# A change to a kernel

A Trainium2 kernel in Tile. Each change is traced through the code before it is run; then its result is given, and at the end why.

## The inputs

The reference program's inputs, by name, type and shape:

~~~text
x: float32 [8, 256, 256]
ctx_1024: float32 [8, 120, 256]
L0_attn_Wq: float32 [256, 1024]
L0_attn_Wk: float32 [256, 1024]
L0_attn_Wv: float32 [256, 1024]
L0_attn_Wo: float32 [1024, 256]
L0_attn_bo: float32 [256]
L0_xattn_Wq: float32 [256, 256]
L0_xattn_Wk: float32 [256, 256]
L0_xattn_Wv: float32 [256, 256]
L0_xattn_gru_wih: float32 [768, 256]
L0_xattn_gru_whh: float32 [768, 256]
L0_xattn_gru_bih: float32 [768]
L0_xattn_gru_bhh: float32 [768]
L0_xattn_slot_norm_w: float32 [256]
L0_xattn_input_norm_w: float32 [256]
L0_ffn_gate_w: float32 [256, 8]
L0_ffn_gate_b: float32 [8]
L0_ffn_sh_w1: float32 [256, 1024]
L0_ffn_sh_b1: float32 [1024]
L0_ffn_sh_w2: float32 [1024, 256]
L0_ffn_sh_b2: float32 [256]
L0_ffn_ew1: float32 [8, 256, 1024]
L0_ffn_eb1: float32 [8, 1024]
L0_ffn_ew2: float32 [8, 1024, 256]
L0_ffn_eb2: float32 [8, 256]
~~~

## The kernel

This version passes the check below. Parts that the changes do not touch are left out, as marked.

~~~python
from contextlib import ExitStack
from functools import partial
import concourse.bass as bass
import concourse.tile as tile
from concourse import mybir
from concourse.bass import ds, ts
from concourse.masks import make_identity
from concourse._compat import with_exitstack
F32 = mybir.dt.float32
I32 = mybir.dt.int32
U16 = mybir.dt.uint16
AF = mybir.ActivationFunctionType
ALU = mybir.AluOpType
AX = mybir.AxisListType
B, S, D = 8, 256, 256
NT = B * S
MC = 120
H, HD = 16, 64
NE, FF = 8, 1024
P = 128
DC = D // P
BLK = 512
NBLK = NT // BLK
NSUB = BLK // P
BPB = BLK // S
NPAIR = H // 2
FC = FF // P
ITERS = 3
RT = 256
NSTEP = NT // RT
NPAIRT = 2 * NT // RT
NSINGLE = (2 * NT + NE * (P - 1)) // P - 2 * NPAIRT
NTILE = NPAIRT + NSINGLE
TILES = [t for k in range(NSINGLE) for t in (2 * k, 2 * k + 1, NPAIRT + k)]
TILES += range(2 * NSINGLE, NPAIRT)
ROWS = NE * NT + RT
SHARED_FIRST = 4
DW = D + 16
LN_EPS = 1e-5
RMS_EPS = 1e-6
ATT_EPS = 1e-6
TOPK_EPS = 1e-9
NEG = -1e9
LNEXP = "natural_log_exp_and_others"
SIGTANH = "sigmoid_and_others"
@with_exitstack
def decoder_kernel(
# ... lines 48 to 65 left out
    vecs: bass.AP,
    rows: bass.AP,
    b2: bass.AP,
    out: bass.AP,
):
    nc = tc.nc
    const = ctx.enter_context(tc.tile_pool(name="const", bufs=1))
    act = ctx.enter_context(tc.tile_pool(name="act", bufs=1))
    stat = ctx.enter_context(tc.tile_pool(name="stat", bufs=4))
    pools = {}
    def big(name):
        return pools["big"].tile([P, 2, 512], F32, tag="big", name=name)
    def bank(name):
        return pools["bk"].tile([P, 512], F32, tag="bk", name=name)
    flip = [0]
    def evac(dst, src):
        flip[0] ^= 1
        if flip[0]:
            nc.vector.tensor_copy(dst, src)
        else:
            nc.scalar.copy(dst, src)
    XW = [act.tile([P, NSUB, DW], F32, tag=f"X{i}", name=f"X{i}") for i in range(NBLK)]
    X = [t[:, :, 0:D] for t in XW]
    XT = [act.tile([P, DC, BLK], F32, tag=f"XT{i}", name=f"XT{i}") for i in range(NBLK)]
    def load_x(i):
        nc.sync.dma_start(X[i], x[ts(i, BLK), :].rearrange("(n p) d -> p n d", p=P))
    ident = const.tile([P, P], F32, name="ident")
    make_identity(nc, ident)
    ones = const.tile([P, P], F32, name="ones")
    nc.vector.memset(ones, 1.0)
    eps_ln = const.tile([P, 1], F32, name="eps_ln")
    nc.vector.memset(eps_ln, LN_EPS)
    eps_rms = const.tile([P, 1], F32, name="eps_rms")
    nc.vector.memset(eps_rms, RMS_EPS)
    eps_att = const.tile([P, 1], F32, name="eps_att")
    nc.vector.memset(eps_att, ATT_EPS)
    def power(dst, src, exponent, **kw):
        nc.scalar.activation(dst, src, AF.Ln, **kw)
        nc.scalar.activation(dst, dst, AF.Exp, scale=exponent)
    mask = const.tile([P, 384], F32, name="mask")
    nc.vector.memset(mask, 0.0)
    for c0 in (0, 256):
        nc.gpsimd.affine_select(
            out=mask[:, c0 : c0 + P],
            in_=mask[:, c0 : c0 + P],
            compare_op=ALU.is_ge,
            fill=NEG,
            base=0,
            pattern=[[-1, P]],
            channel_multiplier=1,
        )
    rank = const.tile([P, NE], F32, name="rank")
    nc.gpsimd.iota(
        rank, pattern=[[-1, NE]], base=NE, channel_multiplier=0, allow_small_or_imprecise_dtypes=True
    )
    xd = tc.dram_tile([ROWS, DW], F32, name="xd")
    yd = tc.dram_tile([2 * (NT + 1), D], F32, name="yd")
    for i in range(NBLK):
        nc.gpsimd.memset(XW[i][:, :, D:DW], 0.0)
        nc.gpsimd.iota(
            XW[i][:, :, D],
            pattern=[[2 * P, NSUB]],
            base=2 * (i * BLK + 1),
            channel_multiplier=2,
            allow_small_or_imprecise_dtypes=True,
        )
    for h in range(2):
        nc.sync.dma_start(
            X[0][:, ts(h, NSUB // 2), :], x[ts(h, BLK // 2), :].rearrange("(n p) d -> p n d", p=P)
        )
    vec_sb = const.tile([P, vecs.shape[1]], F32, name="vec_sb")
    bo_sb = const.tile([P, D], F32, name="bo_sb")
    gate_sb = const.tile([P, DC, NE], F32, name="gate_sb")
# ... lines 139 to 144 left out
    xwq_sb = const.tile([P, DC, D], F32, name="xwq_sb")
    xwk_sb = const.tile([P, DC, D], F32, name="xwk_sb")
    xwv_sb = const.tile([P, DC, D], F32, name="xwv_sb")
    wih_sb = const.tile([P, DC, 3 * D], F32, name="wih_sb")
    whh_sb = const.tile([P, DC, 3 * D], F32, name="whh_sb")
    def load_stage2():
        for t, w in ((xwk_sb, xwk), (xwq_sb, xwq), (xwv_sb, xwv), (wih_sb, wihT), (whh_sb, whhT), (gate_sb, gate_w)):
            nc.sync.dma_start(t, w.rearrange("(c p) o -> p c o", p=P))
    cs = ctx.enter_context(tc.tile_pool(name="cs", bufs=1, side="right"))
    c_sb = cs.tile([MC, B, D], F32, name="c_sb")
    cr = cs.tile([MC, B], F32, name="cr")
    def context_normed(j):
        if 0 <= j < B:
            csq = cs.tile([MC, D], F32, tag="csq", name=f"csq_{j}")
            nc.scalar.activation(csq, c_sb[:, j, :], AF.Square, accum_out=cr[:, j : j + 1])
        if j == B:
            power(cr, cr, -0.5, bias=eps_rms[:MC], scale=1.0 / D)
        b = j - B - 1
        if 0 <= b < B:
            nc.gpsimd.tensor_tensor(
                c_sb[:, b, :], c_sb[:, b, :], cr[:, b : b + 1].to_broadcast([MC, D]), ALU.mult
            )
    def load_shared():
        w1_sb = sh.tile([P, DC, FF], F32, name="sh1")
        w2_sb = sh.tile([P, FC, D], F32, name="sh2")
        nc.sync.dma_start(w1_sb, sh_w1.rearrange("(c p) f -> p c f", p=P))
        nc.sync.dma_start(w2_sb, sh_w2.rearrange("(c p) d -> p c d", p=P))
        return w1_sb, w2_sb
    def to_feature_major(i):
        for dc in range(DC):
            pt = bank(f"xt_{i}_{dc}")
            for n in range(NSUB):
                nc.tensor.transpose(pt[:, ts(n, P)], X[i][:, n, ts(dc, P)], ident)
            evac(XT[i][:, dc, :], pt)
    def moments(x, mv=None, parts=None):
        if mv is None:
            mv = stat.tile([P, NSUB, 2], F32, tag="mv", name="mv")
        for n in range(x.shape[1]) if parts is None else parts:
            st = stat.tile([P, 6], F32, tag="bnst", name="bnst")
            nc.vector.bn_stats(st, x[:, n, :])
            nc.vector.bn_aggr(mv[:, n, :], st)
        return mv
    def root(x, mv):
        k = x.shape[1]
        rstd = stat.tile([P, NSUB], F32, tag="rstd", name="rstd")[:, 0:k]
        step = stat.tile([P, NSUB], F32, tag="step", name="step")[:, 0:k]
        power(rstd, mv[:, 0:k, 1], -0.5, bias=eps_ln)
        nc.vector.scalar_tensor_tensor(step, mv[:, 0:k, 1], LN_EPS, rstd, ALU.add, ALU.mult)
        nc.vector.scalar_tensor_tensor(step, step, -0.5, rstd, ALU.mult, ALU.mult)
        nc.vector.scalar_tensor_tensor(rstd, step, 1.5, rstd, ALU.add, ALU.mult)
        return rstd
    def scaled(x, mv, rstd, parts):
        for n in parts:
            nc.vector.tensor_scalar(
                x[:, n, :], x[:, n, :], mv[:, n, 0:1], rstd[:, n : n + 1], ALU.subtract, ALU.mult
            )
    def normalize(x, mv):
        scaled(x, mv, root(x, mv), range(x.shape[1]))
    MV = {}
    def layernorm(x):
        normalize(x, moments(x))
    ctx.enter_context(tc.manual_schedule(engines={mybir.EngineType.PE, mybir.EngineType.Activation}))
    with (
        tc.tile_pool(name="a1", bufs=1) as a1,
        tc.tile_pool(name="a2", bufs=2) as a2,
        tc.tile_pool(name="a4", bufs=4) as a4,
        tc.manual_schedule(engines={mybir.EngineType.DVE, mybir.EngineType.Pool}),
    ):
        psum1 = ExitStack()
        ps_s = psum1.enter_context(tc.tile_pool(name="ps_s", bufs=3, space=bass.MemoryType.PSUM))
        ps_o = psum1.enter_context(tc.tile_pool(name="ps_o", bufs=2, space=bass.MemoryType.PSUM))
        ps_m = psum1.enter_context(tc.tile_pool(name="ps_m", bufs=3, space=bass.MemoryType.PSUM))
        pools["bk"] = ps_m
        wq_sb = a1.tile([P, DC, H * HD], F32, name="wq_sb")
        wk_sb = a1.tile([P, DC, H * HD], F32, name="wk_sb")
        wv_sb = a1.tile([P, DC, H * HD], F32, name="wv_sb")
        wo_sb = a1.tile([P, NPAIR, D], F32, name="wo_sb")
# ... lines 222 to 234 left out
        V = [None] * NBLK
        OT = [None] * NBLK
        steps = [(i, pr, bi) for i in range(NBLK) for pr in range(NPAIR) for bi in range(BPB)]
        live = {}
        def project(g, which):
            i, pr = divmod(g, NPAIR)
            w = (wq_sb, wk_sb)[which]
            pq = bank(f"pq_{g}_{which}")
            for dc in range(DC):
                nc.tensor.matmul(pq, w[:, dc, ts(pr, P)], XT[i][:, dc, :], start=dc == 0, stop=dc == DC - 1)
            t = a4.tile([P, BLK], F32, tag=f"qk{which}", name=f"qk_{g}_{which}")
            nc.vector.tensor_copy(t, pq)
            qk[g, which] = t
        def values(i, n, hf):
            if V[i] is None:
                V[i] = a2.tile([P, NSUB, H * HD], F32, tag="v", name=f"v_{i}")
            pv = bank(f"pv_{i}_{n}_{hf}")
            for dc in range(DC):
                nc.tensor.matmul(
                    pv, XT[i][:, dc, ts(n, P)], wv_sb[:, dc, ts(hf, 512)], start=dc == 0, stop=dc == DC - 1
                )
            nc.vector.tensor_copy(V[i][:, n, ts(hf, 512)], pv)
        def scores(k):
            i, pr, bi = steps[k]
            g = i * NPAIR + pr
            qT, kT = qk[g, 0], qk[g, 1]
            t0 = bi * S
            pp = [ps_s.tile([P, 512], F32, tag="pp", name=f"pp_{k}_{h}") for h in range(2)]
            rows2 = [slice(h * HD, (h + 1) * HD) for h in range(2)]
            for h, r in enumerate(rows2):
                nc.tensor.matmul(pp[h][:, 0:P], qT[r, ds(t0, P)], kT[r, ds(t0, P)], start=True, stop=True)
            for h, r in enumerate(rows2):
                nc.tensor.matmul(pp[h][:, P:384], qT[r, ds(t0 + P, P)], kT[r, ds(t0, S)], start=True, stop=True)
            live[k] = pp
        seg = (slice(0, P), slice(P, 384))
        def least(k):
            pp = live.pop(k)
            sc = a4.tile([P, 2, 384], F32, tag="sc", name=f"sc_{k}")
            nmax = stat.tile([P, 2, 2], F32, tag="nmax", name="nmax")
            for h in range(2):
                for t in range(2):
                    nc.vector.tensor_tensor_reduce(
                        out=sc[:, h, seg[t]],
                        in0=pp[h][:, seg[t]],
                        in1=mask[:, seg[t]],
                        scale=-(HD**-0.5),
                        scalar=3.0e38,
                        op0=ALU.add,
                        op1=ALU.min,
                        accum_out=nmax[:, t, h : h + 1],
                    )
            sums = stat.tile([P, 2, 2], F32, tag="sums", name="sums")
            for h in range(2):
                for t in range(2):
                    nc.scalar.activation(
                        sc[:, h, seg[t]],
                        sc[:, h, seg[t]],
                        AF.Exp,
                        scale=-1.0,
                        bias=nmax[:, t, h : h + 1],
                        accum_out=sums[:, t, h : h + 1],
                    )
            live[k] = sc, sums
        def weigh(k):
            sc, sums = live[k]
            nc.vector.reciprocal(sums, sums)
            for t in range(2):
                w = seg[t].stop - seg[t].start
                nc.gpsimd.tensor_tensor(
                    sc[:, :, seg[t]],
                    sc[:, :, seg[t]],
                    sums[:, t, :].unsqueeze(2).to_broadcast([P, 2, w]),
                    ALU.mult,
                )
        def split(k):
            sc, sums = live.pop(k)
            n = 2 * 384
            planes = a2.tile([P, 2, n], U16, tag="planes", name=f"planes_{k}")
            nc.scalar.copy(planes, sc.rearrange("p h c -> p (h c)").bitcast(U16).rearrange("p (n w) -> p w n", w=2))
            turned = a2.tile([P, 2 * n // P, P], U16, tag="turned", name=f"turned_{k}")
            nc.sync.dma_start_transpose(turned, planes.rearrange("p w n -> p (w n)"))
            live[k] = turned
        def joined(k):
            turned = live.pop(k)
            pT = a2.tile([P, 2, 384], F32, tag="pT", name=f"pT_{k}")
            nc.vector.tensor_copy(
                pT.rearrange("p h c -> p (h c)").bitcast(U16).rearrange("p (n w) -> p w n", w=2),
                turned.rearrange("p (w c) q -> p w (c q)", w=2),
            )
            live[k] = pT
        def attend_values(k):
            i, pr, bi = steps[k]
            pT = live.pop(k)
            if OT[i] is None:
                OT[i] = a2.tile([P, NPAIR, BLK], F32, tag="ot", name=f"ot_{i}")
            po = ps_o.tile([P, 512], F32, tag="po", name=f"po_{k}")[:, 0:S]
            for c, q0 in ((0, 0), (1, P)):
                for h in range(2):
                    nc.tensor.matmul(
                        po[ts(h, HD), q0:S],
                        V[i][:, 2 * bi + c, ts(2 * pr + h, HD)],
                        pT[:, h, 0:S] if c == 0 else pT[:, h, S:384],
                        start=c == 0,
                        stop=c == 1,
                    )
            if i + 1 < NBLK:
                nc.scalar.copy(OT[i][:, pr, ts(bi, S)], po)
            else:
                nc.vector.tensor_copy(OT[i][:, pr, ts(bi, S)], po)
        def add_bo(i):
            nc.gpsimd.tensor_tensor(X[i], X[i], bo_sb.unsqueeze(1).to_broadcast([P, NSUB, D]), ALU.add)
        def outputs(i, n):
            py = bank(f"py_{i}_{n}")[:, 0:D]
            for pr in range(NPAIR):
                nc.tensor.matmul(py, OT[i][:, pr, ts(n, P)], wo_sb[:, pr, :], start=pr == 0, stop=pr == NPAIR - 1)
            nc.vector.tensor_tensor(X[i][:, n, :], py, X[i][:, n, :], ALU.add)
            MV[i] = moments(X[i], MV.get(i), (n,))
        def between(i, j):
            nxt, prev = i + 1 < NBLK, i > 0
            if nxt and j == 0:
                to_feature_major(i + 1)
                add_bo(i + 1)
            if nxt and j in V_AT:
                values(i + 1, *divmod(V_AT.index(j), 2))
            if prev and nxt:
                if j in O_AT:
                    outputs(i - 1, O_AT.index(j))
                if j == O_AT[-1] + 1:
                    RS[i - 1] = root(X[i - 1], MV[i - 1])
                half = j - O_AT[-1] - 1
                if half in (0, 1):
                    scaled(X[i - 1], MV[i - 1], RS[i - 1], range(2 * half, 2 * half + 2))
                if j == 2 * NPAIR - 1:
                    to_feature_major(i - 1)
            if i in (1, 2):
                context_normed(2 * NPAIR * (i - 1) + j - 3)
        V_AT = (2, 3, 4, 6, 7, 8, 10, 11)
        O_AT = (1, 5, 9, 12)
        RS = {}
        ahead = 3
        idle = ps_s.tile([P, 512], F32, tag="pp", name="idle")
        def keep_running(n):
            for _ in range(n):
                nc.tensor.matmul(idle[:, 0:P], ones, ones, start=True, stop=True)
        pt0 = [bank(f"xt_0_{dc}") for dc in range(DC)]
        keep_running(8)
# ... lines 381 to 385 left out
        for dc in range(DC):
            evac(XT[0][:, dc, :], pt0[dc])
        keep_running(1)
        add_bo(0)
        for which in range(2):
            project(0, which)
        for k in range(2):
            scores(k)
            least(k)
        weigh(0)
        values(0, 0, 0)
        split(0)
        values(0, 0, 1)
        weigh(1)
        split(1)
        for which in range(2):
            project(1, which)
        scores(2)
        least(2)
        for n in range(1, NSUB):
            for hf in range(2):
                values(0, n, hf)
        project(2, 0)
        for k in range(len(steps)):
            i, j = divmod(k, 2 * NPAIR)
            if k + ahead - 1 < len(steps):
                weigh(k + ahead - 1)
            if k + ahead < len(steps):
                scores(k + ahead)
                least(k + ahead)
            if k + ahead - 1 < len(steps):
                split(k + ahead - 1)
            joined(k)
            if k + 5 < 2 * NBLK * NPAIR:
                project(*divmod(k + 5, 2))
            elif k >= len(steps) - NSUB:
                outputs(NBLK - 2, k - len(steps) + NSUB)
            between(i, j)
            attend_values(k)
        normalize(X[NBLK - 2], MV[NBLK - 2])
        for n in range(NSUB):
            outputs(NBLK - 1, n)
        normalize(X[NBLK - 1], MV[NBLK - 1])
        psum1.close()
        pools["big"] = ctx.enter_context(tc.tile_pool(name="ps_big", bufs=2, space=bass.MemoryType.PSUM))
        pools["bk"] = ctx.enter_context(tc.tile_pool(name="ps_bk", bufs=4, space=bass.MemoryType.PSUM))
    sh = ctx.enter_context(tc.tile_pool(name="sh", bufs=1, side="right"))
    fr = ctx.enter_context(tc.tile_pool(name="fr", bufs=1, side="right"))
    fr2 = ctx.enter_context(tc.tile_pool(name="fr2", bufs=2, side="right"))
    stage2 = ExitStack()
    bp = stage2.enter_context(tc.tile_pool(name="bp", bufs=1))
    b1 = stage2.enter_context(tc.tile_pool(name="b1", bufs=1))
    b2p = stage2.enter_context(tc.tile_pool(name="b2", bufs=2))
    shared = load_shared()
    zeros = b1.tile([P, DW], F32, name="zeros")
    nc.gpsimd.memset(zeros, 0.0)
    nc.sync.dma_start(
        xd.rearrange("(p r) d -> p r d", p=P), zeros.unsqueeze(1).to_broadcast([P, ROWS // P, DW])
    )
    fh = ctx.enter_context(tc.tile_pool(name="fh", bufs=2, side="right"))
    nsub_all = NBLK * NSUB
    hot1 = fr.tile([P, nsub_all, NE], F32, name="hot1")
    hot2 = fr.tile([P, nsub_all, NE], F32, name="hot2")
    wt1 = fr.tile([P, nsub_all], F32, name="wt1")
    wt2 = fr.tile([P, nsub_all], F32, name="wt2")
    slots = [fr.tile([P, nsub_all], I32, name=f"slot{j}") for j in range(2)]
    cur = fr.tile([P, nsub_all, NE], F32, name="cur")
    before = fr.tile([P, nsub_all + 1, NE], F32, name="before")
    nc.gpsimd.memset(before[:, 0, :], 0.0)
    upper = fr.tile([P, P], F32, name="upper")
    nc.gpsimd.memset(upper, 1.0)
    nc.gpsimd.affine_select(
        out=upper,
        in_=upper,
        compare_op=ALU.is_gt,
        fill=0.0,
        base=0,
        pattern=[[1, P]],
        channel_multiplier=-1,
    )
    def iota(name, pattern):
        n = 1
        for _, c in pattern:
            n *= c
        t = fr.tile([P, n], F32, name=name)
        nc.gpsimd.iota(t, pattern=pattern, base=0, channel_multiplier=0, allow_small_or_imprecise_dtypes=True)
        return t
# ... lines 473 to 475 left out
    pair_no = fr.tile([P, NTILE], F32, name="pair_no")
    pair_row = fr.tile([P, NTILE], F32, name="pair_row")
    left_no = fr.tile([P, NTILE], F32, name="left_no")
    def count(t, n, pattern, base=0):
        nc.gpsimd.iota(
            t[:, n], pattern=pattern, base=base, channel_multiplier=0, allow_small_or_imprecise_dtypes=True
        )
    two, one = slice(0, NPAIRT), slice(NPAIRT, NTILE)
    count(pair_no, two, [[1, NPAIRT]])
    count(pair_row, two, [[RT, NPAIRT]])
    for h in range(2):
        n = (NSINGLE + 1 - h) // 2
        count(pair_no, slice(NPAIRT + h, NTILE, 2), [[1, n]], NPAIRT)
    count(pair_row, one, [[P, NSINGLE]], NPAIRT * RT)
    nc.gpsimd.memset(left_no[:, two], float(NT))
    nc.gpsimd.memset(left_no[:, NPAIRT - 1 : NPAIRT], float(NSINGLE))
    count(left_no, one, [[1, NSINGLE]])
    gate_b = fr.tile([P, NE], F32, name="gate_b")
    nc.sync.dma_start(gate_b, rows[0:1, D : D + NE].to_broadcast([P, NE]))
    shared_b = fr.tile([P, D], F32, name="shared_b")
    nc.sync.dma_start(shared_b, b2[NE : NE + 1, :].to_broadcast([P, D]))
    def tt(o, a, b, op):
        nc.vector.tensor_tensor(o, a, b, op)
    pnT = b1.tile([P, DC, B, MC], F32, name="pnT")
    M = b1.tile([P, DC, B, MC], F32, name="M")
    G = b1.tile([MC, B, 3 * D], F32, name="G")
    brz = b1.tile([P, 4], F32, name="brz")
    nc.vector.tensor_tensor(brz, bih[:, 0:4], bhh[:, 0:4], ALU.add)
    AT = bp.tile([P, DC, D], F32, name="AT")
    C = bp.tile([P, DC, 3 * D], F32, name="C")
    def context_transposed():
        for dc in range(DC):
            for hf in range(2):
                pt = bank(f"pn_{dc}_{hf}")
                for k in range(4):
                    nc.tensor.transpose(pt[:, ds(k * MC, MC)], c_sb[:, 4 * hf + k, ts(dc, P)], ident[:MC, :MC])
                nc.vector.tensor_scalar(
                    pnT[:, dc, ts(hf, 4), :].rearrange("p b m -> p (b m)"),
                    pt[:, 0 : 4 * MC],
                    w_inp[:, dc : dc + 1],
                    None,
                    ALU.mult,
                )
    def weights_joined():
        for d in range(DC):
            pa = bank(f"pa_{d}")
            for o in range(DC):
                nc.tensor.matmul(pa[:, 0:D], xwk_sb[:, o, ts(d, P)], xwq_sb[:, o, :], start=o == 0, stop=o == DC - 1)
            evac(AT[:, d, :], pa[:, 0:D])
        for d in range(DC):
            pc = big(f"pc_{d}")
            for hf in range(2):
                for o in range(DC):
                    nc.tensor.matmul(
                        pc[:, hf, 0:384],
                        xwv_sb[:, o, ts(d, P)],
                        wih_sb[:, o, ts(hf, 384)],
                        start=o == 0,
                        stop=o == DC - 1,
                    )
            evac(C[:, d, :].rearrange("p (a b) -> p a b", a=2), pc[:, :, 0:384])
    def keys():
        for hf in range(2):
            for d in range(DC):
                pm = bank(f"pm_{d}_{hf}")
                for o in range(DC):
                    nc.tensor.matmul(
                        pm[:, 0 : 4 * MC],
                        AT[:, o, ts(d, P)],
                        pnT[:, o, ts(hf, 4), :].rearrange("p b m -> p (b m)"),
                        start=o == 0,
                        stop=o == DC - 1,
                    )
                nc.vector.tensor_scalar(
                    M[:, d, ts(hf, 4), :].rearrange("p b m -> p (b m)"),
                    pm[:, 0 : 4 * MC],
                    w_slot[:, d : d + 1],
                    D**-0.5,
                    ALU.mult,
                    ALU.mult,
                )
    def given(b):
        pg = big(f"pg_{b}")
        for hf in range(2):
            for o in range(DC):
                nc.tensor.matmul(
                    pg[:MC, hf, 0:384], pnT[:, o, b, :], C[:, o, ts(hf, 384)], start=o == 0, stop=o == DC - 1
                )
        evac(G[:, b, :].rearrange("p (a c) -> p a c", a=2), pg[:MC, :, 0:384])
    phases = [(it, i) for it in range(ITERS) for i in range(NBLK)]
    RR, AT_ = {}, {}
    def norms(p):
        if p >= len(phases):
            return
        it, i = phases[p]
        sq = b2p.tile([P, DC, BLK], F32, tag="sq", name=f"sq_{p}")
        nc.gpsimd.tensor_tensor(sq, XT[i], XT[i], ALU.mult)
        nc.gpsimd.tensor_tensor(sq[:, 0, :], sq[:, 0, :], sq[:, 1, :], ALU.add)
        pr = bank(f"pr_{p}")
        nc.tensor.matmul(pr[:MC, :], ones[:, :MC], sq[:, 0, :], start=True, stop=True)
        rr = b2p.tile([MC, BLK], F32, tag="rr", name=f"rr_{p}")
        power(rr, pr[:MC, :], -0.5, bias=eps_rms[:MC], scale=1.0 / D)
        RR[p] = rr
    def softmax(p):
# ... lines 580 to 583 left out
        for bi in range(BPB):
# ... lines 585 to 592 left out
        at = b2p.tile([MC, BPB, S], F32, tag="at", name=f"at_{p}", bufs=4)
        tt(at.rearrange("p a b -> p (a b)"), pz[:MC, :], RR.pop(p), ALU.mult)
        nm = stat.tile([MC, BPB], F32, tag="nm", name="nm")
        sm = stat.tile([MC, BPB], F32, tag="sm", name="sm")
        nc.vector.tensor_reduce(nm, at, AX.X, ALU.max, negate=True)
        for bi in range(BPB):
# ... lines 599 to 604 left out
    def shares(p):
        if p >= len(phases):
            return
        atf = AT_[p].rearrange("p a b -> p (a b)")
        pd = bank(f"pd_{p}")
        nc.tensor.matmul(pd[:MC, :], ones[:MC, :MC], atf, start=True, stop=True)
        den = b2p.tile([MC, BLK], F32, tag="den", name=f"den_{p}")
        power(den, pd[:MC, :], -1.0, bias=eps_att[:MC])
        tt(atf, atf, den, ALU.mult)
# ... lines 614 to 637 left out
    def phase(p, between):
        it, i = phases[p]
        sT = XT[i]
        def tmp(tag):
            return b2p.tile([P, DC, BLK], F32, tag=tag, name=f"{tag}_{p}")
# ... lines 643 to 667 left out
    def residual(i):
        for n2 in range(NSUB // 2):
            pt = bank(f"st_{i}_{n2}").rearrange("p (a b) -> p a b", b=D)
            for a in range(2):
                for dc in range(DC):
                    nc.tensor.transpose(pt[:, a, ts(dc, P)], XT[i][:, dc, ts(2 * n2 + a, P)], ident)
            tt(X[i][:, ts(n2, 2), :], pt, X[i][:, ts(n2, 2), :], ALU.add)
        MV[i] = moments(X[i])
    def norm(i):
        normalize(X[i], MV[i])
    def route(i, between):
        route_turn(i)
        between()
        route_rest(i)
    def route_turn(i):
        to_feature_major(i)
    def route_rest(i):
        shape = [P, NSUB, NE]
        def t(name):
            return fr2.tile(shape, F32, tag=name, name=f"{name}_{i}")
        def s(name):
            return fr2.tile([P, NSUB], F32, tag=name, name=f"{name}_{i}")
        def wide(a):
            return a.unsqueeze(2).to_broadcast(shape)
# ... lines 692 to 706 left out
        def best(src, k, hot, first):
            top = s(f"top{k}")
            nc.vector.tensor_reduce(top, src, AX.X, ALU.max)
            tt(hot, src, wide(top), ALU.is_equal)
            tt(hot, hot, rankb, ALU.mult)
            nc.vector.tensor_reduce(first, hot, AX.X, ALU.max)
            tt(hot, hot, wide(first), ALU.is_equal)
            return top
# ... lines 715 to 722 left out
        nc.vector.reciprocal(den, den)
        tt(wt1[:, blk], top1, den, ALU.mult)
        tt(wt2[:, blk], top2, den, ALU.mult)
        tt(cur[:, blk, :], hot1[:, blk, :], hot2[:, blk, :], ALU.add)
        for g in range(i * NSUB, (i + 1) * NSUB):
            tt(before[:, g + 1, :], before[:, g, :], cur[:, g, :], ALU.add)
    def place(i):
        blk = ts(i, NSUB)
        shape = [P, NSUB, NE]
        pc = bank(f"place_{i}")[:, 0 : NSUB * NE]
        flat = [a[:, blk, :].rearrange("p n e -> p (n e)") for a in (cur, before)]
        nc.tensor.matmul(pc, upper, flat[0], start=True, stop=False)
        nc.tensor.matmul(pc, ones, flat[1], start=False, stop=True)
        row = fr2.tile(shape, F32, tag="row", name=f"row_{i}")
        tt(
            row,
            pc.rearrange("p (n e) -> p n e", e=NE),
            first_row[:, 0:NE].unsqueeze(1).to_broadcast(shape),
            ALU.add,
        )
        for j, hot in enumerate((hot1, hot2)):
            tt(hot[:, blk, :], hot[:, blk, :], row, ALU.mult)
            at_row = fr2.tile([P, NSUB], F32, tag=f"at_row{j}", name=f"at_row{j}_{i}")
            nc.vector.tensor_reduce(at_row, hot[:, blk, :], AX.X, ALU.add)
            nc.vector.tensor_copy(slots[j][:, blk], at_row)
        for n in range(NSUB):
            for slot in slots:
                g = i * NSUB + n
                nc.gpsimd.indirect_dma_start(
                    out=xd[:, :],
                    out_offset=bass.IndirectOffsetOnAxis(ap=slot[:, g : g + 1], axis=0),
                    in_=XW[i][:, n, :],
                    in_offset=None,
                )
    tile_rank = fr.tile([P, NTILE], F32, name="tile_rank")
    def tables():
        pt = bank("total")[:, 0:NE]
        nc.tensor.matmul(pt, ones, before[:, nsub_all, :], start=True, stop=True)
        total = fr.tile([P, NE], F32, name="total")
        nc.vector.tensor_copy(total, pt)
        none = float(NE * NT)
        def steps_below(name, x):
            more = fr.tile([P, NE, NSTEP], F32, name=f"more_{name}")
            shape = [P, NE, NSTEP]
            tt(more, x.unsqueeze(2).to_broadcast(shape), steps_rt.unsqueeze(1).to_broadcast(shape), ALU.is_gt)
            num = fr.tile([P, NE], F32, name=f"num_{name}")
            nc.vector.tensor_reduce(num, more, AX.X, ALU.add)
            return num
        def ends(name, num):
            end = [fr.tile([P, NE], F32, name=f"end_{name}{k}") for k in range(2)]
            nc.vector.tensor_copy(end[0], num)
            q, step = 0, 1
            while step < NE:
                nc.vector.tensor_copy(end[1 - q][:, 0:step], end[q][:, 0:step])
                tt(end[1 - q][:, step:], end[q][:, step:], end[q][:, : NE - step], ALU.add)
                q, step = 1 - q, 2 * step
            return end[q]
        def owners(name, end, no):
            shape = [P, NTILE, NE]
            past = fr.tile(shape, F32, name=f"past_{name}")
            tt(past, end.unsqueeze(1).to_broadcast(shape), no.unsqueeze(2).to_broadcast(shape), ALU.is_le)
            te = fr.tile([P, NTILE], F32, name=f"te_{name}")
            nc.vector.tensor_reduce(te, past, AX.X, ALU.add)
            return te
        def looked_up(name, te, origin):
            shape = [P, NTILE, NE + 1]
            mine = fr.tile(shape, F32, name=f"mine_{name}")
            tt(mine, te.unsqueeze(2).to_broadcast(shape), experts.unsqueeze(1).to_broadcast(shape), ALU.is_equal)
            tt(mine, mine, origin.unsqueeze(1).to_broadcast(shape), ALU.mult)
            tr = fr.tile([P, NTILE], F32, name=f"tr_{name}")
            nc.vector.tensor_reduce(tr, mine, AX.X, ALU.add)
            return tr
# ... lines 795 to 797 left out
        left = fr.tile([P, NE], F32, name="left")
        tt(left, anyof, pairs, ALU.subtract)
        pair_end, left_end = ends("pairs", pairs), ends("left", left)
        pair_origin = fr.tile([P, NE + 1], F32, name="pair_origin")
        left_origin = fr.tile([P, NE + 1], F32, name="left_origin")
        for origin in (pair_origin, left_origin):
            nc.vector.tensor_copy(origin, first_row)
        nc.vector.scalar_tensor_tensor(
            left_origin[:, 0:NE], pairs, float(RT), first_row[:, 0:NE], ALU.mult, ALU.add
        )
        tt(pairs, pair_end, pairs, ALU.subtract)
        nc.vector.scalar_tensor_tensor(
            pair_origin[:, 0:NE], pairs, -float(RT), first_row[:, 0:NE], ALU.mult, ALU.add
        )
        te = owners("pairs", pair_end, pair_no)
        tr = looked_up("pairs", te, pair_origin)
        tt(tr, tr, pair_row, ALU.add)
        nc.vector.tensor_scalar(tr, tr, none, None, ALU.min)
        over = fr.tile([P, 1], F32, name="over")
        nc.vector.tensor_scalar(over, pair_end[:, NE - 1 : NE], -float(NPAIRT), 0.0, ALU.add, ALU.max)
        nc.vector.tensor_scalar(over, over, -2.0, None, ALU.mult)
        tt(left_no[:, one], left_no[:, one], over.to_broadcast([P, NSINGLE]), ALU.add)
        te2 = owners("left", left_end, left_no)
        tr2 = looked_up("left", te2, left_origin)
        free = fr.tile([P, NTILE], F32, name="free")
        nc.vector.tensor_scalar(free, te, float(NE), None, ALU.is_ge)
        for a, b, n in ((te, te2, float(NE)), (tr, tr2, none)):
            nc.vector.scalar_tensor_tensor(b, b, -n, free, ALU.add, ALU.mult)
            tt(a, a, b, ALU.add)
        nc.vector.tensor_scalar(te, te, float(NE - 1), None, ALU.min)
        nc.vector.tensor_scalar(tile_rank, te, -1.0, float(NE), ALU.mult, ALU.add)
        tei = fr.tile([P, NTILE], I32, name="tei")
        nc.vector.tensor_copy(tei, te)
        tri = fr.tile([P, NTILE], I32, name="tri")
        nc.vector.tensor_copy(tri, tr)
        return tei, tri
    def nothing():
        pass
    def both(*fs):
        def f():
            for g, *args in fs:
                g(*args)
        return f
    context_transposed()
    weights_joined()
    keys()
    for p in range(2):
        norms(p)
        softmax(p)
    for b in range(B):
        given(b)
        if b in (1, 3):
            to_feature_major(NBLK - 2 + b // 2)
    shares(0)
    last = len(phases) - NBLK
    for p in range(len(phases)):
        work = [[(shares, p + 1)], [(norms, p + 2), (softmax, p + 2)], [], []]
        if p > last + 2:
            work[0].append((place, p - last - 3))
        if p > last + 1:
            work[0].append((norm, p - last - 2))
            work[2].append((route, p - last - 2, partial(residual, p - last - 1)))
        elif p > last:
            work[2].append((residual, p - last - 1))
        phase(p, [both(*w) for w in work])
    stage2.close()
    f2 = ctx.enter_context(tc.tile_pool(name="f2", bufs=2))
    f1 = ctx.enter_context(tc.tile_pool(name="f1", bufs=1))
    wff = ctx.enter_context(tc.tile_pool(name="wff", bufs=2))
    def up(w1_sb, bias, rhs, name):
        hT = fh.tile([P, FC, RT], F32, tag="hT", name=f"hT_{name}")
        w = rhs.shape[2]
        for c2 in range(FC // 2):
            ph = big(f"ph_{name}_{c2}")
            for a in range(2):
                c = 2 * c2 + a
                for dc in range(DC):
                    nc.tensor.matmul(
                        ph[:, a, 0:w],
                        w1_sb[:, dc, ts(c, P)],
                        rhs[:, dc, :],
                        start=dc == 0,
                        stop=dc == DC - 1,
                    )
            for a in range(2):
                c = 2 * c2 + a
                nc.scalar.activation(hT[:, c, 0:w], ph[:, a, 0:w], AF.Gelu_apprx_tanh, bias=bias[:, c : c + 1])
        return hT
    def down_group(po, w2_sb, hT, a):
        for c in range(FC):
            nc.tensor.matmul(po, hT[:, c, ts(a, P)], w2_sb[:, c, :], start=c == 0, stop=c == FC - 1)
    def down(w2_sb, hT, name, between=nothing, groups=RT // P):
        po = bank(f"pf_{name}").rearrange("p (a b) -> p a b", b=D)
        for a in range(groups):
            if a:
                between()
            down_group(po[:, a, :], w2_sb, hT, a)
        return po
    Z = [f1.tile([P, NSUB, D], F32, name=f"Z{i}") for i in range(NBLK)]
    HT = {}
    def shared_up(u):
        i, h = divmod(u, BLK // RT)
        HT["s", u] = up(shared[0], b1c[:, NE, :], XT[i][:, :, ts(h, RT)], f"s{u}")
    def shared_bias(u):
        i, h = divmod(u, BLK // RT)
        nc.vector.scalar_tensor_tensor(
            Z[i][:, ts(h, RT // P), :],
            X[i][:, ts(h, RT // P), :],
            2.0,
            shared_b.unsqueeze(1).to_broadcast([P, RT // P, D]),
            ALU.mult,
            ALU.add,
        )
    def shared_down(u):
        i, h = divmod(u, BLK // RT)
        if u < SHARED_FIRST:
            shared_bias(u)
        hT = HT.pop(("s", u))
        po = bank(f"pf_s{u}").rearrange("p (a b) -> p a b", b=D)
        down_group(po[:, 0, :], shared[1], hT, 0)
        yield
        down_group(po[:, 1, :], shared[1], hT, 1)
        z = Z[i][:, ts(h, RT // P), :]
        tt(z, z, po, ALU.add)
        yield
    TI, TW = {}, {}
    def groups(t):
        return 2 if t < NPAIRT else 1
    def rows_of(table, row, t):
        return table[ds(row, groups(t) * P), :].rearrange("(n p) d -> p n d", p=P)
    def tile_fetch(t):
        row = nc.sync.value_load(tri[0:1, t : t + 1], min_val=0, max_val=ROWS - RT)
        xg = f2.tile([P, 2, DW], F32, tag="xg", name=f"xg_{t}", bufs=4)[:, 0 : groups(t), :]
        nc.sync.dma_start(xg, rows_of(xd, row, t))
        TI[t] = [None, xg]
    def tile_weights(t):
        e = nc.sync.value_load(tei[0:1, t : t + 1], min_val=0, max_val=NE - 1)
        w1_sb = wff.tile([P, DC, FF], F32, tag="w1", name=f"w1_{t}")
        w2_sb = wff.tile([P, FC, D], F32, tag="w2", name=f"w2_{t}")
        bt = f2.tile([P, FC], F32, tag="bt", name=f"bt_{t}", bufs=3)
        b2t = f2.tile([P, D], F32, tag="b2t", name=f"b2t_{t}", bufs=3)
        nc.sync.dma_start(w1_sb, ew1[ds(e, 1), :, :].rearrange("e (c p) f -> p (e c) f", p=P))
        nc.sync.dma_start(bt, vecs[:, ds(e * FC, FC)])
        TW[t] = [w1_sb, w2_sb, bt, b2t, e]
    def tile_weights2(t):
        w1_sb, w2_sb, bt, b2t, e = TW[t]
        nc.sync.dma_start(w2_sb, ew2[ds(e, 1), :, :].rearrange("e (c p) d -> p (e c) d", p=P))
        nc.sync.dma_start(b2t, b2[ds(e, 1), :].to_broadcast([P, D]))
    def tile_turn(t):
        xg = TI[t][1]
        n = groups(t)
        pt = bank(f"xg_{t}")[:, 0 : DC * n * P].rearrange("p (c r) -> p c r", c=DC)
        for dc in range(DC):
            for k in range(n):
                nc.tensor.transpose(pt[:, dc, ts(k, P)], xg[:, k, ts(dc, P)], ident)
        xgT = f2.tile([P, DC, RT], F32, tag="xgT", name=f"xgT_{t}")[:, :, 0 : n * P]
        nc.vector.tensor_copy(xgT, pt)
        to = f2.tile([P, 2], I32, tag="to", name=f"to_{t}", bufs=3)
        nc.vector.scalar_tensor_tensor(
            to[:, 0:n], xg[:, :, D + 1], tile_rank[:, t : t + 1], xg[:, :, D], ALU.is_equal, ALU.add
        )
        TI[t][0:2] = to, xgT
    def tile_up(t):
        (to, xgT), (w1_sb, w2_sb, bt, b2t, e) = TI[t], TW[t]
        HT["t", t] = up(w1_sb, bt, xgT, f"t{t}")
    def tile_down(t):
        (to, xgT), (w1_sb, w2_sb, bt, b2t, e) = TI.pop(t), TW.pop(t)
        n = groups(t)
        po = down(w2_sb, HT.pop(("t", t)), f"t{t}", groups=n)
        yo = f2.tile([P, 2, D], F32, tag="yo", name=f"yo_{t}")[:, 0:n, :]
        tt(yo, po[:, 0:n, :], b2t.unsqueeze(1).to_broadcast([P, n, D]), ALU.add)
        for k in range(n):
            nc.gpsimd.indirect_dma_start(
                out=yd[:, :],
                out_offset=bass.IndirectOffsetOnAxis(ap=to[:, k : k + 1], axis=0),
                in_=yo[:, k, :],
                in_offset=None,
            )
    Y = {}
    def fetch_back(i):
        y = f2.tile([P, NSUB, 2, D], F32, tag="y", name=f"y_{i}")
        nc.sync.dma_start(
            y, yd[2 * (i * BLK + 1) : 2 * ((i + 1) * BLK + 1), :].rearrange("(n p j) d -> p n j d", p=P, j=2)
        )
        Y[i] = y
    def take_back(i):
        for n in range(NSUB):
            g = i * NSUB + n
            for j, wt in enumerate((wt2, wt1)):
                z = Z[i][:, n, :]
                nc.vector.scalar_tensor_tensor(z, Y[i][:, n, j, :], wt[:, g : g + 1], z, ALU.mult, ALU.add)
    def finish(i, n0, n1):
        layernorm(Z[i][:, n0:n1, :])
        nc.sync.dma_start(out[ts(i, BLK), :].rearrange("(n p) d -> p n d", p=P)[:, n0:n1, :], Z[i][:, n0:n1, :])
    nunit = NT // RT
    shared_up(0)
    place(1)
    residual(3)
    nc.scalar.preload_act_table_set(LNEXP)
    norm(2)
    norm(3)
    part = [shared_down(u) for u in range(nunit)]
    def parts(u):
        next(part[u])
        next(part[u])
    next(part[0])
    route_turn(2)
    next(part[0])
    route_turn(3)
    route_rest(2)
    route_rest(3)
    shared_up(1)
    place(2)
    next(part[1])
    place(3)
    next(part[1])
    tei, tri = tables()
    tile_weights(TILES[0])
    tile_weights2(TILES[0])
    for t in TILES[:3]:
        tile_fetch(t)
    for u in range(2, SHARED_FIRST):
        shared_up(u)
        next(part[u])
        if u == SHARED_FIRST - 1:
            tile_weights(TILES[1])
            tile_turn(TILES[0])
        next(part[u])
    for u in range(SHARED_FIRST, nunit):
        shared_bias(u)
    for k, t in enumerate(TILES):
        tile_up(t)
        for t2 in TILES[k + 3 : k + 4]:
            tile_fetch(t2)
        for t2 in TILES[k + 2 : k + 3]:
            tile_weights(t2)
        for t2 in TILES[k + 1 : k + 2]:
            tile_turn(t2)
        if k:
            tile_down(TILES[k - 1])
        for t2 in TILES[k + 1 : k + 2]:
            tile_weights2(t2)
    tile_down(TILES[-1])
    engines = {mybir.EngineType.PE, mybir.EngineType.Activation, mybir.EngineType.DVE, mybir.EngineType.Pool}
    ctx.enter_context(tc.manual_schedule(engines=engines))
    half = NSUB // 2
    shared_up(4)
    fetch_back(0)
    shared_up(5)
    fetch_back(1)
    take_back(0)
    parts(4)
    take_back(1)
    shared_up(6)
    nc.scalar.preload_act_table_set(LNEXP)
    for i in range(2):
        finish(i, 0, NSUB)
    fetch_back(2)
    parts(5)
    shared_up(7)
    nc.scalar.preload_act_table_set(LNEXP)
    take_back(2)
    finish(2, 0, NSUB)
    fetch_back(3)
    next(part[6])
    take_back(3)
    next(part[6])
    finish(3, 0, half)
    po = [bank(f"pf_s7_{a}")[:, 0:D] for a in range(half)]
    hT = HT.pop(("s", 7))
    for a in range(half):
        n = half + a
        down_group(po[a], shared[1], hT, a)
        z = Z[3][:, n : n + 1, :]
        tt(z, z, po[a].unsqueeze(1), ALU.add)
        finish(3, n, n + 1)
def kernel(**inputs):
    import numpy as _np
    import concourse.bacc as _bacc
    import concourse.tile as _tile
    from concourse import mybir as _mybir
    from concourse.bass_utils import run_bass_kernel_spmd as _run
    a = {k: _np.asarray(v) for k, v in inputs.items()}
    def columns(v):
        return v.reshape(-1, P).T
# ... lines 1083 to 1095 left out
    )
    rows = _np.concatenate([a["L0_attn_bo"], a["L0_ffn_gate_b"]])[None, :]
    b2 = _np.concatenate([a["L0_ffn_eb2"], a["L0_ffn_sh_b2"][None, :]], axis=0)
    args_np = [
        ("x", a["x"].reshape(NT, D)),
        ("ctx", a["ctx_1024"]),
        ("wq", a["L0_attn_Wq"]),
# ... lines 1103 to 1121 left out
    for name, v in args_np:
        v = _np.ascontiguousarray(v)
        arrays[f"in_{name}_dram"] = v
        args.append(
            nc.dram_tensor(f"in_{name}_dram", v.shape, _mybir.dt.from_np(v.dtype), kind="ExternalInput").ap()
        )
    args.append(nc.dram_tensor("out_0_dram", (NT, D), F32, kind="ExternalOutput").ap())
# ... lines 1129 to 1133 left out
~~~

## The check

Each version is built for the chip and then run in the instruction-level simulator with its race detector on. The run must end, and the outputs must be finite and agree with the reference within bounds. A version can fail by a data race, a semaphore race, a deadlock, NaN or inf, wrong values, a read of memory that it has not written, or a refusal by the build. The simulator fills memory that was never written with NaN and refuses most reads of bytes that still belong to an earlier tile. Tile gives a tile its slot at its first write; tiles of one tag take their slots in the order in which the code first writes them, while other ready work may be reordered; a deadlock over slots is found when the kernel is built. The race detector takes semaphore waits and drains, with what follows from them, as order. Queue order serves between TensorE's matmuls and transposes, except in the row-tile case below; on another engine it does not order a compute instruction's write after an earlier compute instruction's read, whatever the distance. It also counts as data races, when nothing orders them, two engines on one PSUM bank and 32-partition quadrant, reads included; two matmuls from different row tiles of one tiling mode into one bank and quadrant; and two Pool instructions in which different Q7 cores both read or both write the same 16 partitions, the cores being counted from each operand's start partition. A wait on an engine's compute instruction covers its earlier compute instructions. Most reads of SBUF or PSUM bytes last written under another tensor's name are refused, padding included.

## Change 1, to the kernel above

~~~diff
--- before.py
+++ after.py
@@ -34,7 +34,7 @@
 TILES = [t for k in range(NSINGLE) for t in (2 * k, 2 * k + 1, NPAIRT + k)]
 TILES += range(2 * NSINGLE, NPAIRT)
 ROWS = NE * NT + RT
-SHARED_FIRST = 4
+SHARED_FIRST = 5
 DW = D + 16
 LN_EPS = 1e-5
 RMS_EPS = 1e-6
@@ -310,7 +310,12 @@
             sc, sums = live.pop(k)
             n = 2 * 384
             planes = a2.tile([P, 2, n], U16, tag="planes", name=f"planes_{k}")
-            nc.scalar.copy(planes, sc.rearrange("p h c -> p (h c)").bitcast(U16).rearrange("p (n w) -> p w n", w=2))
+            words = sc.rearrange("p h c -> p (h c)").bitcast(U16).rearrange("p (n w) -> p w n", w=2)
+            if steps[k][0] + 1 < NBLK:
+                nc.scalar.copy(planes, words)
+            else:
+                nc.gpsimd.tensor_copy(planes[:, :, ts(1, n // 2)], words[:, :, ts(1, n // 2)])
+                nc.scalar.copy(planes[:, :, ts(0, n // 2)], words[:, :, ts(0, n // 2)])
             turned = a2.tile([P, 2 * n // P, P], U16, tag="turned", name=f"turned_{k}")
             nc.sync.dma_start_transpose(turned, planes.rearrange("p w n -> p (w n)"))
             live[k] = turned
@@ -337,10 +342,7 @@
                         start=c == 0,
                         stop=c == 1,
                     )
-            if i + 1 < NBLK:
-                nc.scalar.copy(OT[i][:, pr, ts(bi, S)], po)
-            else:
-                nc.vector.tensor_copy(OT[i][:, pr, ts(bi, S)], po)
+            nc.scalar.copy(OT[i][:, pr, ts(bi, S)], po)
         def add_bo(i):
             nc.gpsimd.tensor_tensor(X[i], X[i], bo_sb.unsqueeze(1).to_broadcast([P, NSUB, D]), ALU.add)
         def outputs(i, n):
@@ -389,39 +391,43 @@
         add_bo(0)
         for which in range(2):
             project(0, which)
-        for k in range(2):
-            scores(k)
-            least(k)
+        values(0, 0, 0)
+        scores(0)
+        least(0)
+        values(0, 0, 1)
+        scores(1)
+        least(1)
         weigh(0)
-        values(0, 0, 0)
         split(0)
-        values(0, 0, 1)
+        for which in range(2):
+            project(1, which)
         weigh(1)
         split(1)
-        for which in range(2):
-            project(1, which)
+        values(0, 1, 0)
         scores(2)
         least(2)
-        for n in range(1, NSUB):
-            for hf in range(2):
-                values(0, n, hf)
+        for m in range(3, 2 * NSUB):
+            values(0, *divmod(m, 2))
         project(2, 0)
-        for k in range(len(steps)):
+        last = len(steps)
+        for k in range(last + 1):
             i, j = divmod(k, 2 * NPAIR)
-            if k + ahead - 1 < len(steps):
+            if k + ahead - 1 < last:
                 weigh(k + ahead - 1)
-            if k + ahead < len(steps):
+            if k + ahead < last:
                 scores(k + ahead)
                 least(k + ahead)
-            if k + ahead - 1 < len(steps):
+            if k:
+                if k > last - NSUB:
+                    outputs(NBLK - 2, k - 1 - last + NSUB)
+                attend_values(k - 1)
+            if k + ahead - 1 < last:
                 split(k + ahead - 1)
-            joined(k)
-            if k + 5 < 2 * NBLK * NPAIR:
-                project(*divmod(k + 5, 2))
-            elif k >= len(steps) - NSUB:
-                outputs(NBLK - 2, k - len(steps) + NSUB)
-            between(i, j)
-            attend_values(k)
+            if k < last:
+                joined(k)
+                if k + 5 < 2 * NBLK * NPAIR:
+                    project(*divmod(k + 5, 2))
+                between(i, j)
         normalize(X[NBLK - 2], MV[NBLK - 2])
         for n in range(NSUB):
             outputs(NBLK - 1, n)
@@ -516,12 +522,13 @@
                     None,
                     ALU.mult,
                 )
-    def weights_joined():
+    def attention_joined():
         for d in range(DC):
             pa = bank(f"pa_{d}")
             for o in range(DC):
                 nc.tensor.matmul(pa[:, 0:D], xwk_sb[:, o, ts(d, P)], xwq_sb[:, o, :], start=o == 0, stop=o == DC - 1)
             evac(AT[:, d, :], pa[:, 0:D])
+    def inputs_joined():
         for d in range(DC):
             pc = big(f"pc_{d}")
             for hf in range(2):
@@ -838,8 +845,9 @@
             for g, *args in fs:
                 g(*args)
         return f
+    attention_joined()
     context_transposed()
-    weights_joined()
+    inputs_joined()
     keys()
     for p in range(2):
         norms(p)
@@ -952,7 +960,7 @@
                 nc.tensor.transpose(pt[:, dc, ts(k, P)], xg[:, k, ts(dc, P)], ident)
         xgT = f2.tile([P, DC, RT], F32, tag="xgT", name=f"xgT_{t}")[:, :, 0 : n * P]
         nc.vector.tensor_copy(xgT, pt)
-        to = f2.tile([P, 2], I32, tag="to", name=f"to_{t}", bufs=3)
+        to = f2.tile([P, 2], I32, tag="to", name=f"to_{t}", bufs=6)
         nc.vector.scalar_tensor_tensor(
             to[:, 0:n], xg[:, :, D + 1], tile_rank[:, t : t + 1], xg[:, :, D], ALU.is_equal, ALU.add
         )
@@ -960,25 +968,37 @@
     def tile_up(t):
         (to, xgT), (w1_sb, w2_sb, bt, b2t, e) = TI[t], TW[t]
         HT["t", t] = up(w1_sb, bt, xgT, f"t{t}")
+    outs = []
     def tile_down(t):
         (to, xgT), (w1_sb, w2_sb, bt, b2t, e) = TI.pop(t), TW.pop(t)
         n = groups(t)
         po = down(w2_sb, HT.pop(("t", t)), f"t{t}", groups=n)
-        yo = f2.tile([P, 2, D], F32, tag="yo", name=f"yo_{t}")[:, 0:n, :]
+        yo = f2.tile([P, 2, D], F32, tag="yo", name=f"yo_{t}", bufs=3)[:, 0:n, :]
         tt(yo, po[:, 0:n, :], b2t.unsqueeze(1).to_broadcast([P, n, D]), ALU.add)
         for k in range(n):
-            nc.gpsimd.indirect_dma_start(
+            put = nc.gpsimd.indirect_dma_start(
                 out=yd[:, :],
                 out_offset=bass.IndirectOffsetOnAxis(ap=to[:, k : k + 1], axis=0),
                 in_=yo[:, k, :],
                 in_offset=None,
             )
+            if outs:
+                tc.declare_no_dep(put.ins, group="outs", reason="other rows")
+            tc.add_to_no_dep_group("outs", put.ins)
+            outs.append(put)
     Y = {}
     def fetch_back(i):
         y = f2.tile([P, NSUB, 2, D], F32, tag="y", name=f"y_{i}")
-        nc.sync.dma_start(
+        load = nc.sync.dma_start(
             y, yd[2 * (i * BLK + 1) : 2 * ((i + 1) * BLK + 1), :].rearrange("(n p j) d -> p n j d", p=P, j=2)
         )
+        for put in outs:
+            tc.add_manual_dep(
+                load.ins,
+                put.ins.name,
+                mybir.DependencyInfo(mybir.DependencyClass.Sync, mybir.DependencyReason.DATA),
+                reason="rows of the tokens",
+            )
         Y[i] = y
     def take_back(i):
         for n in range(NSUB):
@@ -1012,17 +1032,16 @@
     place(3)
     next(part[1])
     tei, tri = tables()
+    tile_fetch(TILES[0])
     tile_weights(TILES[0])
     tile_weights2(TILES[0])
-    for t in TILES[:3]:
+    for t in TILES[1:3]:
         tile_fetch(t)
     for u in range(2, SHARED_FIRST):
         shared_up(u)
-        next(part[u])
-        if u == SHARED_FIRST - 1:
-            tile_weights(TILES[1])
-            tile_turn(TILES[0])
-        next(part[u])
+        parts(u)
+    tile_weights(TILES[1])
+    tile_turn(TILES[0])
     for u in range(SHARED_FIRST, nunit):
         shared_bias(u)
     for k, t in enumerate(TILES):
@@ -1041,27 +1060,23 @@
     engines = {mybir.EngineType.PE, mybir.EngineType.Activation, mybir.EngineType.DVE, mybir.EngineType.Pool}
     ctx.enter_context(tc.manual_schedule(engines=engines))
     half = NSUB // 2
-    shared_up(4)
-    fetch_back(0)
+    for i in range(2):
+        fetch_back(i)
     shared_up(5)
-    fetch_back(1)
-    take_back(0)
-    parts(4)
-    take_back(1)
     shared_up(6)
     nc.scalar.preload_act_table_set(LNEXP)
     for i in range(2):
+        take_back(i)
+        fetch_back(i + 2)
+    parts(5)
+    for i in range(2):
         finish(i, 0, NSUB)
-    fetch_back(2)
-    parts(5)
+    parts(6)
     shared_up(7)
     nc.scalar.preload_act_table_set(LNEXP)
     take_back(2)
     finish(2, 0, NSUB)
-    fetch_back(3)
-    next(part[6])
     take_back(3)
-    next(part[6])
     finish(3, 0, half)
     po = [bank(f"pf_s7_{a}")[:, 0:D] for a in range(half)]
     hT = HT.pop(("s", 7))
~~~

### Trace

1. The diff, in order.
 - `SHARED_FIRST` 4 to 5: which shared units run before the tiles; tag `hT`, tiles `Z`.
 - `split`: for block 3, half of `planes` is copied on Pool and half on ScalarE.
 - `attend_values`: `po` is always evacuated by ScalarE.
 - Stage 1 prologue: `values`, `project`, `weigh` reordered.
 - Main loop: 65 trips, `attend_values(k - 1)` one trip late; tags `pT`, `po`, `ot`, `v`, `turned`.
 - `weights_joined` split in two, with `attention_joined` first.
 - `to` 3 to 6 buffers, `yo` 2 to 3.
 - `tile_down`: scatters to `yd` declared free of one another; `fetch_back` gets a manual dependency on each.
 - Fetch order and tail order: tags `xg`, `y`, `hT`.

2. `split`. `words` is [128, 2, 768] U16, and `n // 2` is 384, so `ts(1, 384)` is 384:768 and `ts(0, 384)` is 0:384. Together they cover `planes`. Is a U16 copy legal and exact on Pool? Both operands are SBUF, and a 16-bit integer is below 2^24, so fp32 passage keeps it. Pool's `weigh` wrote `sc` just before: every operand starts at partition 0, so core c meets only its own sixteen partitions, and Tile tracks the dependency. The transpose reads both halves and depends on both writers.

3. Prologue. `values` is called with (0,0), (0,1), (1,0), then `divmod(m, 2)` for m = 3..7, giving (1,1) to (3,1): all eight. `scores(2)` needs g = 1, and `project(1, 0)` and `project(1, 1)` stand before it. `project(2, 0)` closes the prologue, and trip 0 makes (2, 1). `scores(4)` in trip 1 has both halves.

4. Main loop, `last` = 64. Trip 0 does weigh(2), scores(3), least(3), split(2), joined(0), project(2, 1). Trip 1 begins attending with step 0. Trip 63 attends 62 and joins 63; trip 64 runs only `outputs(2, 3)` and `attend_values(63)`, so `divmod(64, 16)` = (4, 0) reaches no index.
 - Does delay exhaust `pT` (two slots)? `joined(k)` takes the slot of `pT_{k-2}`, whose reader attend(k-2) was in trip k-1. It is free without a later instruction.
 - `turned` has two slots: split(k+2)'s transpose sits on the SP queue until joined(k) reads its slot. joined(k) needs only transpose k, earlier on that queue, and its own pT slot. ScalarE's attend copy before split(k+2) needs joined(k-1), from an earlier trip. No circle.

5. Block edges. `OT[i-1]` is complete after attend of its step 15, now in trip (i, 0); `outputs(i - 1, 0)` comes at (i, 1), after that trip's attend. For block 2, k = 61..64 gives n = 0..3. `OT[i+1]` is first written at (i+1, 1), needing `outputs(i-1, 3)` from (i, 12). `V[i+1]` begins at (i, 2), after the last reader of `V[i-1]` in (i, 0). Each first write follows the release it needs.

6. `po` now always goes through ScalarE, which may read PSUM and write SBUF; the two `po` slots alternate, with a Tile dependency from copy to the next matmul. `attention_joined` writes `AT` from `xwk_sb` and `xwq_sb`, loaded under those names, before `keys` reads it. `inputs_joined` keeps `C` ahead of `given`.

7. Shared units and tail. Units 2, 3, 4 each run up then both parts, so no `hT` slot is left held. Unit 4 reads `XT[2]`, turned by `route_turn(2)`. `shared_bias` covers u < 5 inside the generator and 5..7 in the loop. Tail: s5 and s6 hold both `hT` slots, and parts(5) and parts(6) free them before shared_up(7). `y` has two slots: fetch_back(2) follows take_back(0), fetch_back(3) follows take_back(1). Each `finish` follows its `take_back` and parts; units 5, 6 and 7 reach `Z` in time. Space grows by 2048 + 96 bytes per partition; the later pools sum to roughly 195 KiB of 208, so it fits.

8. The scatters. Old code let Tile see each as a write of `yd[:, :]`, so each waited for the last. Now `tc.declare_no_dep(put.ins, group="outs", reason="other rows")` drops that edge. Are the rows really other rows? `to` is `(xg[:, :, D + 1] == tile_rank) + xg[:, :, D]`. A real row has column D set by iota to 2·(token + 1) and lands in its own row, 2 or above. A padding row comes from the zeros written to `xd`: column D is 0, column D+1 is 0, and `tile_rank` = NE - te with te at most 7, hence 1 to 8. The comparison gives 0, so `to` = 0: every padding row goes to `yd` row 0.

9. Does padding occur? NPAIRT = 16 and NSINGLE = 5112 // 128 - 32 = 7, so 23 tiles cover 4096 + 896 = 4992 rows for 4096 assignments. At least 896 rows are padding, spread over at least four tiles. Unused tiles take `tr` = NE·NT, all zeros, and both scatters of such a pair tile target row 0 entirely. The exact split is in `tables`, partly left out.

10. What else orders two scatters? `yo` with three slots orders tile t+3 after tile t only; `to` with six is looser. The two scatters of one pair tile read one `yo` and have no wait between them. They leave from the Pool queue, and the Trainium skill states in its DMA rules that nothing orders DMAs across the 16 engines and that even one queue does not order their writes; the ordering it gives a kernel author is the completion semaphore. So row 0 gets writes from several DMAs with no order.

11. Does it hurt values? `fetch_back(0)` starts at row 2 and waits on every put through the manual dependencies, on the reading that the first argument is the dependent one. Row 0 is never read, so values stand. The overlap is still two writes to one DRAM range without order, unless the detector leaves out declared groups, which no printed line shows.

12. Weighing. Stage 1, PSUM, slots and tail close. The one access left open is step 8's: scatters whose "other rows" claim is false for padding. It needs padding in neighbouring scatters, likely from the slack of 896 rows. The forecast is a data race on `yd` row 0, with a fair chance that the detector does not see it.

Verdict before the run: it fails with a data race (chance of passing: 46 in 100).

### Result

The version failed with a data race.

~~~text
RaceCondition: Single-core race (core 0)
WRITE(yd_98) without proper synchronization with prior op WRITE(yd_98) that updates DMASW6_49 to 96, but this WRITE only waited on DMASW6_49 >= 80. Both are SDMA packets (numbered per (queue, engine) ring, over the whole run, in the order their producers registered them): prior is packets on SWDGE queue 0 (qPoolDynamic) engines 8,9,10,11,12,13,14,15 (#46 on engine 0); current is packets on SWDGE queue 0 (qPoolDynamic) engines 8,9,10,11,12,13,14,15 (#48 on engine 0): the two DMAs spray these bytes over their engines differently (or the simulator does not know which engine moves which byte of on [cut]
Prior Instruction I-5920 :  PL DMACopy wait:S[DVE_49]>=1008 out=[dt.float32@yd_98_set:[[256, 4098], [1, 256]]] in=[dt.float32@yo_18_5916_set:[[512, 128], [1, 256]], dt.int32@to_18_5723_set:[[2, 128], [1, 1]], R[Pool_last_index_5918]] queue=qPoolDynamic mode=Copy oob_is_err=True cce_op=AluOpType.bypass single_packet=False ant_dge_precooked=False  update:S[DMASW6_49]+=16
Current Instruction I-6009 :  PL DMACopy wait:S[DMASW0_49]>=96 out=[dt.float32@yd_98_set:[[256, 4098], [1, 256]]] in=[dt.float32@yo_6_6002_set+256:[[512, 128], [1, 256]], dt.int32@to_6_5814_set+1:[[2, 128], [1, 1]], R[Pool_last_index_6007]] queue=qPoolDynamic mode=Copy oob_is_err=True cce_op=AluOpType.bypass single_packet=False ant_dge_precooked=False  update:S[DMASW0_49]+=16
~~~

## Trying a fix

Steps 8 and 10 found it: I-5920 scatters yo_18, I-6009 the second half of yo_6, adjacent tiles in TILES; both send zero rows to yd row 0. The current write waits on DMASW6_49 >= 80, not 96. A repair needs a separate padding row per scatter.

~~~diff
--- before.py
+++ after.py
@@ -32,4 +32,5 @@
 NSINGLE = (2 * NT + NE * (P - 1)) // P - 2 * NPAIRT
 NTILE = NPAIRT + NSINGLE
+SPARE = 2 * NTILE
 TILES = [t for k in range(NSINGLE) for t in (2 * k, 2 * k + 1, NPAIRT + k)]
 TILES += range(2 * NSINGLE, NPAIRT)
@@ -120,5 +121,5 @@
     )
     xd = tc.dram_tile([ROWS, DW], F32, name="xd")
-    yd = tc.dram_tile([2 * (NT + 1), D], F32, name="yd")
+    yd = tc.dram_tile([SPARE + 2 * NT, D], F32, name="yd")
     for i in range(NBLK):
         nc.gpsimd.memset(XW[i][:, :, D:DW], 0.0)
@@ -126,5 +127,5 @@
             XW[i][:, :, D],
             pattern=[[2 * P, NSUB]],
-            base=2 * (i * BLK + 1),
+            base=SPARE + 2 * i * BLK,
             channel_multiplier=2,
             allow_small_or_imprecise_dtypes=True,
@@ -961,4 +962,6 @@
         xgT = f2.tile([P, DC, RT], F32, tag="xgT", name=f"xgT_{t}")[:, :, 0 : n * P]
         nc.vector.tensor_copy(xgT, pt)
+        for k in range(n):
+            nc.vector.tensor_scalar(xg[:, k, D : D + 1], xg[:, k, D : D + 1], float(2 * t + k), None, ALU.max)
         to = f2.tile([P, 2], I32, tag="to", name=f"to_{t}", bufs=6)
         nc.vector.scalar_tensor_tensor(
@@ -991,5 +994,6 @@
         y = f2.tile([P, NSUB, 2, D], F32, tag="y", name=f"y_{i}")
         load = nc.sync.dma_start(
-            y, yd[2 * (i * BLK + 1) : 2 * ((i + 1) * BLK + 1), :].rearrange("(n p j) d -> p n j d", p=P, j=2)
+            y,
+            yd[SPARE + 2 * i * BLK : SPARE + 2 * (i + 1) * BLK, :].rearrange("(n p j) d -> p n j d", p=P, j=2),
         )
         for put in outs:
~~~

Padding of tile t, half k, now goes to row 2t + k, at most 45; token rows start at SPARE = 46, so the maximum leaves them alone and no two scatters share a row. fetch_back reads from row 46 on. SBUF does not grow, and yd gains 44 DRAM rows. The remaining risks are a second race behind this one, chiefly between the scatters and fetch_back, and left-out lines that use column D. Passing is likelier than not. Chance of passing: 82 in 100.

The patched version passed the check.

The patched version passes, with every declaration kept. It was not run on a chip. The patch cures the fault for the check: padding rows of different scatters no longer meet, though those inside one scatter still share a row. The largest such row is 44, within the forecast's bound of 45. That token rows stay apart rests partly on left-out lines. The patch adds 39 small VectorE instructions and no wait of one scatter on another. A separate padding row is one repair, not the only one: the text before the run says "needs", but keeping the dependency between the scatters, as before the change, would order their writes too.

## Why change 1 failed

The deciding rule is the Trainium skill's, from its page "DMA: Bandwidth & Descriptors": one queue does not order the writes of two DMAs; the ordering a kernel author has is a wait on the first one's completion semaphore, direct or through a chain of waits. Before the change Tile supplied that order, since each scatter counted as a write of all of `yd`. The declaration removed it, and its reason, "other rows", was false for padding.

In the failing version `fetch_back` starts at row 2, so row 0 is never read.

On a chip. Only the checker objects to this; by the code and the pages no harm to the result on a chip follows (not run).

The trace in hindsight. Step 8 decided it, with step 10 for the missing order. The counts in step 9 hold: 7 singles, 23 tiles, 4992 rows and 896 padding rows.

Step 7's "roughly 195 KiB" is a guess, since not all tiles of the pools are printed. Step 8 rests partly on `route_rest` for column D+1 of real rows, and steps 8 and 9 on `tables`.

The result settles step 11's open doubt: the detector does check writes inside a declared group. That the patched version passes with the declaration kept, each scatter still naming `yd[:, :]`, suggests that it compares the actual rows. The direction of `add_manual_dep` is not tested by this failure; the patched version keeps those lines.

To carry over. When a change declares indirect DMA writes independent, work out the row index of padding and unused entries as well as of real ones; a dump row shared between the DMAs makes the claim false even if nobody reads it.
